# A change to a kernel

A Trainium2 kernel in Tile. Each change is traced through the code before it is run; then its result is given, and at the end why.

## The inputs

From the reference program:

~~~python
kernel_name = 'mk_conv_attn_hybrid_d4_conv_nhwc96_4543e3'
~~~

The reference program's inputs, by name, type and shape:

~~~text
x: float32 [4, 64, 64, 96]
L0_conv_in_proj_w: float32 [384, 96]
L0_conv_conv_w: float32 [192, 1, 3, 3]
L0_conv_conv_b: float32 [192]
L0_conv_x_proj_w: float32 [4, 38, 192]
L0_conv_dt_w: float32 [4, 192, 6]
L0_conv_dt_b: float32 [4, 192]
L0_conv_A_logs: float32 [768, 16]
L0_conv_Ds: float32 [768]
L0_conv_ln_w: float32 [192]
L0_conv_ln_b: float32 [192]
L0_conv_out_proj_w: float32 [96, 192]
L1_conv_in_proj_w: float32 [384, 96]
L1_conv_conv_w: float32 [192, 1, 3, 3]
L1_conv_conv_b: float32 [192]
L1_conv_x_proj_weight: float32 [4, 38, 192]
L1_conv_dt_projs_weight: float32 [4, 192, 6]
L1_conv_dt_projs_bias: float32 [4, 192]
L1_conv_A_logs: float32 [768, 16]
L1_conv_Ds: float32 [768]
L1_conv_ln_gamma: float32 [192]
L1_conv_ln_beta: float32 [192]
L1_conv_out_proj_w: float32 [96, 192]
L2_attn_Wqkv: float32 [96, 288]
L2_attn_bqkv: float32 [288]
L2_attn_Wff: float32 [96, 96]
L2_attn_bff: float32 [96]
L2_ffn_W1: float32 [384, 96]
L2_ffn_b1: float32 [384]
L2_ffn_W2: float32 [96, 384]
L2_ffn_b2: float32 [96]
L3_attn_Wqkv: float32 [96, 288]
L3_attn_bqkv: float32 [288]
L3_attn_Wff: float32 [96, 96]
L3_attn_bff: float32 [96]
L3_ffn_W1: float32 [384, 96]
L3_ffn_b1: float32 [384]
L3_ffn_W2: float32 [96, 384]
L3_ffn_b2: float32 [96]
~~~

## The kernel

This version passes the check below.

~~~python
from contextlib import ExitStack
import concourse.bass as bass
import concourse.tile as tile
from concourse import mybir
from concourse.masks import make_identity
from concourse._compat import with_exitstack
F32 = mybir.dt.float32
F16 = mybir.dt.float16
BF16 = mybir.dt.bfloat16
F8 = mybir.dt.float8e5
AF = mybir.ActivationFunctionType
ALU = mybir.AluOpType
C = 96
D = 192
N = 16
R = 6
K = 4
HW = 64
L = HW * HW
T = 512
NT = L // T
TB = 1024
NTB = L // TB
J = 3
NG = 2
GN = N // NG
MANUAL = {mybir.EngineType.PE, mybir.EngineType.DVE, mybir.EngineType.Activation, mybir.EngineType.Pool}
POOL_N = (1, 4, 7, 10, 13)
@with_exitstack
def kernel_body(ctx: ExitStack, tc: tile.TileContext, ins, out, layers=(0, 1, 2, 3)):
    nc = tc.nc
    NB = out.shape[0]
    wp = ctx.enter_context(tc.tile_pool(name="wp", bufs=1))
    big = ctx.enter_context(tc.tile_pool(name="big", bufs=1))
    sp = ctx.enter_context(tc.tile_pool(name="sp", bufs=1))
    ps = ctx.enter_context(tc.tile_pool(name="ps", bufs=1, space=bass.MemoryType.PSUM))
    dr = ctx.enter_context(tc.tile_pool(name="dr", bufs=1, space=bass.MemoryType.DRAM))
    def st(shape, dtype, tag, bufs, name=None):
        return sp.tile(shape, dtype, tag=tag, name=name or tag, bufs=bufs)
    def psB():
        return ps.tile([128, TB], F32, tag="psB", name="psB", bufs=2)
    def psY():
        return ps.tile([128, TB], F32, tag="psY", name="psY", bufs=1)
    def psM(shape):
        return ps.tile(shape, F32, tag="psM", name="psM", bufs=2)
    def rep(shape, name):
        return st(shape, F32, "rep", 11, name)
    def flow(shape, name, dtype=F32):
        return st(shape, dtype, "flow", 6, name)
    def raw(shape, name):
        return st(shape, F32, "raw", 1, name)
    def wide(shape, name):
        return st(shape, F32, "wide", 4, name)
    def thin(shape, name):
        return st(shape, F32, "thin", 3, name)
    def small(shape, name, dtype=F32):
        return st(shape, dtype, name, 2, name)
    ident = wp.tile([128, 128], F32, tag="ident", name="ident")
    make_identity(nc, ident)
    mhalf = wp.tile([128, 32], F32, tag="mhalf", name="mhalf")
    nc.vector.memset(mhalf, -0.5)
    gmat = wp.tile([C, C], F32, tag="gmat", name="gmat")
    nc.sync.dma_start(gmat, ins["c_gmat"])
    hmask = wp.tile([C, C], F32, tag="hmask", name="hmask")
    nc.sync.dma_start(hmask, ins["c_hmask"])
    m32 = thin([128, 32], "m32")
    nc.vector.tensor_add(m32, ident[:, 0:32], ident[:, 32:64])
    nc.vector.tensor_add(m32, m32, ident[:, 64:96])
    nc.vector.tensor_add(m32, m32, ident[:, 96:128])
    sel = wp.tile([96, N, 128], BF16, tag="sel", name="sel")
    for i in range(2):
        nc.vector.tensor_copy(
            sel[:, :, 64 * i : 64 * i + 64],
            m32[0:96, N * i : N * i + N].unsqueeze(2).broadcast_to([96, N, 64]),
        )
    def per_channel(name, cols, src, tag):
        t = wp.tile([128, J, cols], F32, tag=tag, name=tag)
        for i in range(2):
            nc.sync.dma_start(t[64 * i : 64 * i + 64], src.rearrange("(j c) k -> c j k", c=64))
        return t
    def scan_weights(li):
        p = f"L{li}_"
        a = wp.tile([128, K, J, N], F32, tag=p + "a", name=p + "a")
        for i in range(2):
            for k in range(K):
                nc.sync.dma_start(
                    a[64 * i : 64 * i + 64, k], ins[p + "alog"][k].rearrange("(j c) n -> c j n", c=64)
                )
        nc.scalar.activation(a, a, AF.Exp)
        nc.vector.tensor_scalar_mul(a, a, -1.0)
        return {"a": a, "dtb": per_channel("dtb", K, ins[p + "dtb"], p + "dtb")}
    W = {li: scan_weights(li) for li in layers if li < 2}
    def conv_weights(li):
        p = f"L{li}_"
        w = {"cb": per_channel("cb", 1, ins[p + "cb"], p + "cb")}
        wf = w["wf"] = st([C, 9, D], F32, "wf", 1)
        nc.sync.dma_start(wf, ins[p + "cw"].partition_broadcast(C))
        wx = thin([C, D], "wx")
        nc.sync.dma_start(wx, ins[p + "win"][:, 0:D])
        nc.vector.tensor_mul(wf, wf, wx.unsqueeze(1).broadcast_to([C, 9, D]))
        wz = w["wz"] = st([C, D], F32, "wz", 1)
        nc.sync.dma_start(wz, ins[p + "win"][:, D:])
        return w
    def tail_weights(li):
        p = f"L{li}_"
        lnw, lnb, ds = (per_channel(n, m, ins[p + n], p + n) for n, m in (("lnw", 1), ("lnb", 1), ("ds", K)))
        ow = thin([128, J, C], "ow")
        w1, w2 = (st([128, J, C], F32, n, 1) for n in ("w1", "w2"))
        dsum = small([128, J, 1], "dsum")
        dg = st([128, J, 128], F32, "dg", 1)
        for i in range(2):
            nc.sync.dma_start(ow[64 * i : 64 * i + 64], ins[p + "ow"].rearrange("(j c) o -> c j o", c=64))
        nc.vector.reduce_sum(dsum, ds, axis=mybir.AxisListType.X)
        for j in range(J):
            nc.vector.tensor_scalar_mul(w1[:, j, :], ow[:, j, :], lnw[:, j, :])
            nc.vector.tensor_scalar_mul(w2[:, j, :], ow[:, j, :], lnb[:, j, :])
            nc.vector.tensor_scalar_mul(dg[:, j, :], ident, dsum[:, j, :])
        return {"w1": w1, "w2": w2, "dg": dg}
    def mlp_weights():
        at = [li for li in layers if li >= 2]
        n = len(at)
        ff = st([C + 1, n, C], F32, "w1", 1, "ff")
        w1 = st([C, n, 4 * C], F8, "wz", 1, "w1q")
        w2 = st([128, n, 3, C], F8, "dg", 1, "w2q")
        b1f = small([128, n, 3], "b1f")
        b2f = st([128, n, C], F32, "w2", 1, "b2f")
        def quantized(q, src, shape):
            t = wide(shape, "wq")
            nc.sync.dma_start(t, src)
            nc.vector.tensor_copy(q, t, saturate=False)
        qkv = st([C + 1, n, 3 * C], F32, "wf", 1, "qkv")
        for a, li in enumerate(at):
            p = f"L{li}_"
            for t, name in ((qkv, "qkv"), (ff, "ff")):
                nc.sync.dma_start(t[0:C, a], ins[p + "w" + name])
                nc.sync.dma_start(t[C : C + 1, a], ins[p + "b" + name])
            quantized(w1[:, a], ins[p + "w1"], [C, 4 * C])
            quantized(w2[:, a], ins[p + "w2"].rearrange("(m p) c -> p m c", p=128), [128, 3, C])
            b1 = small([128, 3], "b1q", F8)
            quantized(b1, ins[p + "b1"], [128, 3])
            nc.vector.tensor_copy(b1f[:, a], b1)
            b2 = small([128, C], "b2q", F8)
            quantized(b2, ins[p + "b2"].partition_broadcast(128), [128, C])
            nc.vector.tensor_copy(b2f[:, a], b2)
        return {li: {"qkv": qkv[:, a], "ff": ff[:, a], "w1": w1[:, a], "w2": w2[:, a], "b1f": b1f[:, a], "b2f": b2f[:, a]}
                for a, li in enumerate(at)}
    def rsqrt(var, n, m, eps):
        t = small([n, m], f"rs{m}")
        nc.vector.tensor_scalar_add(t, var, eps)
        r = small([n, m], f"rstd{m}")
        nc.gpsimd.tensor_tensor(r, t, mhalf[0:n, 0:m], ALU.pow)
        return r
    def conv_pieces(w, xin, xc, zg, done):
        norms = []
        for i in range(2):
            stats = small([C, NT, 6], "gst")
            for t in range(NT):
                xb = thin([C, T], "xb")
                nc.sync.dma_start(xb, xin[i][:, t * T : (t + 1) * T])
                if t:
                    yield False
                nc.vector.bn_stats(stats[:, t, :], xb)
            mv = small([C, 2], "gmv")
            nc.vector.bn_aggr(mv, stats)
            yield False
            pm = psM([C, 1])
            nc.tensor.matmul(pm, gmat, mv[:, 0:1], start=True, stop=True)
            yield True
            mean = small([C, 1], "gmean")
            nc.vector.tensor_copy(mean, pm)
            dev = small([C, 1], "gdev")
            nc.vector.tensor_sub(dev, mv[:, 0:1], mean)
            nc.vector.tensor_mul(dev, dev, dev)
            nc.vector.tensor_add(dev, dev, mv[:, 1:2])
            yield False
            pv = psM([C, 1])
            nc.tensor.matmul(pv, gmat, dev, start=True, stop=True)
            yield True
            t = small([C, 1], "grs")
            nc.vector.tensor_scalar_add(t, pv, 1e-5)
            scale = small([C, 1], f"gscale{i}")
            nc.gpsimd.tensor_tensor(scale, t, mhalf[0:C, 0:1], ALU.pow)
            yield False
            shift = small([C, 1], f"gshift{i}")
            nc.vector.scalar_tensor_tensor(shift, mean, -1.0, scale, ALU.mult, ALU.mult)
            norms.append((scale, shift))
        rows = T // HW
        def load(t):
            pads = []
            for i in range(2):
                r0, r1 = t * rows - 1, (t + 1) * rows + 1
                lo, hi = max(r0, 0), min(r1, HW)
                pad = wide([C, rows + 2, HW + 2], "pad")
                nc.vector.memset(pad[:, :, 0:1], 0.0)
                nc.vector.memset(pad[:, :, HW + 1 : HW + 2], 0.0)
                if lo > r0:
                    nc.vector.memset(pad[:, 0, 1 : HW + 1], 0.0)
                if hi < r1:
                    nc.vector.memset(pad[:, rows + 1, 1 : HW + 1], 0.0)
                inner = pad[:, lo - r0 : hi - r0, 1 : HW + 1]
                nc.sync.dma_start(inner, xin[i][:, lo * HW : hi * HW].rearrange("p (r c) -> p r c", c=HW))
                pads.append((pad, inner))
            return pads
        coming = load(0)
        for t in range(NT):
            pads, coming = coming, None
            yield False
            for i in range(2):
                nc.scalar.activation(pads[i][1], pads[i][1], AF.Identity, bias=norms[i][1], scale=norms[i][0])
            yield False
            for j in range(J):
                px = psM([128, T])
                for tap in range(9):
                    for i in range(2):
                        nc.tensor.matmul(
                            px[64 * i : 64 * i + 64], w["wf"][:, tap, 64 * j : 64 * j + 64],
                            pads[i][0][:, tap // 3 : tap // 3 + rows, tap % 3 : tap % 3 + HW],
                            start=(tap == 0), stop=(tap == 8),
                        )
                    if tap % 3 == 2:
                        yield True
                xo = thin([128, T], "xo")
                nc.scalar.activation(xo, px, AF.Silu, bias=w["cb"][:, j, :])
                pz = psM([128, T])
                for i in range(2):
                    nc.tensor.matmul(
                        pz[64 * i : 64 * i + 64], w["wz"][:, 64 * j : 64 * j + 64],
                        pads[i][0][:, 1 : 1 + rows, 1 : 1 + HW], start=True, stop=True,
                    )
                zo = thin([128, T], "zo")
                nc.scalar.activation(zo, pz, AF.Silu)
                nc.sync.dma_start(xc[:, j, t * T : (t + 1) * T], xo)
                nc.sync.dma_start(zg[:, j, t * T : (t + 1) * T], zo)
                if j == J - 1 and t + 1 < NT:
                    coming = load(t + 1)
                if j == J - 1:
                    done[0] += 1
                yield False
    def tail_pieces(w, y, xc, zg, xin, xout, wide=wide, thin=thin, psM=psM):
        U = 256
        for t in range(L // U):
            tt = slice(t * U, (t + 1) * U)
            yu, xu, yt, zu = (wide([128, J, U], n) for n in ("yu", "xu", "yt", "zu"))
            yt = yt.rearrange("p j (q c) -> p (j q c)", q=2).rearrange("p (q j i c) -> p q j i c", q=2, j=J, i=2)
            nc.sync.dma_start(yu, y[:, :, tt])
            nc.sync.dma_start(xu, xc[:, :, tt])
            nc.sync.dma_start(zu, zg[:, :, tt])
            yield False
            stats = small([128, 2, 2, 6], "yst")
            for q in range(2):
                tok = slice(q * 128, (q + 1) * 128)
                pt = psM([128, 2, D])
                for j in range(J):
                    o = pt[:, :, 64 * j : 64 * j + 64]
                    nc.tensor.matmul(o, yu[:, j, tok], ident, start=True, stop=False)
                    nc.tensor.matmul(o, xu[:, j, tok], w["dg"][:, j, :], start=False, stop=True)
                yield True
                nc.scalar.copy(
                    yt[:, q].rearrange("p j i c -> p i j c"), pt.rearrange("p i (j c) -> p i j c", j=J)
                )
                for i in range(2):
                    nc.vector.bn_stats(stats[:, q, i, :], pt[:, i, :])
                yield False
            mv = small([128, 4, 2], "ymv")
            for q in range(2):
                for i in range(2):
                    nc.vector.bn_aggr(mv[:, 2 * q + i, :], stats[:, q, i, :])
            rstd = rsqrt(mv[:, :, 1], 128, 4, 1e-5)
            yield False
            nb = small([128, 4], "ynb")
            nc.vector.scalar_tensor_tensor(nb, mv[:, :, 0], -1.0, rstd, ALU.mult, ALU.mult)
            yield False
            for q in range(2):
                tok = slice(q * 128, (q + 1) * 128)
                at = slice(t * U + q * 128, t * U + (q + 1) * 128)
                xr = thin([C, 2, 128], "xr")
                for i in range(2):
                    nc.sync.dma_start(xr[:, i, :], xin[i][:, at])
                    c = 2 * q + i
                    nc.scalar.activation(
                        yt[:, q, :, i, :], yt[:, q, :, i, :], AF.Identity,
                        bias=nb[:, c : c + 1], scale=rstd[:, c : c + 1],
                    )
                yield False
                pn = psM([128, J, 128])
                for j in range(J):
                    nc.tensor.transpose(pn[:, j, :], yt[:, q, j].rearrange("p i c -> p (i c)"), ident)
                yield True
                gt = thin([128, J, 128], "gt")
                nc.vector.tensor_mul(gt, pn, zu[:, :, tok])
                yield False
                xo = thin([C, 2, 128], "xn")
                for i in range(2):
                    half = slice(64 * i, 64 * i + 64)
                    po = psM([C, 128])
                    nc.tensor.matmul(po, ident[0:C, 0:C], xr[:, i, :], start=True, stop=False)
                    for j in range(J):
                        nc.tensor.matmul(po, w["w1"][half, j, :], gt[half, j, :], start=False, stop=False)
                        nc.tensor.matmul(po, w["w2"][half, j, :], zu[half, j, tok], start=False, stop=(j == J - 1))
                    yield True
                    nc.scalar.copy(xo[:, i, :], po)
                    nc.sync.dma_start(xout[i][:, at], xo[:, i, :])
                    yield i == 0
    def pieces(li, k, t):
        if li == 0:
            if k in (0, 2):
                tt = t if k == 0 else NTB - 1 - t
                img = lambda v: v[:, tt * TB : (tt + 1) * TB]
                return img, [(lambda v: v if k == 0 else v[:, ::-1], lambda o: o)]
            cols = TB // HW
            tt = t if k == 1 else NTB - 1 - t
            img = lambda v: v.rearrange("p (h w) -> p h w", w=HW)[:, :, tt * cols : (tt + 1) * cols]
            def view(v):
                v = v.rearrange("p h w -> p w h")
                return v if k == 1 else v[:, ::-1, ::-1]
            return img, [(view, lambda o: o.rearrange("p (w h) -> p w h", h=HW))]
        img = lambda v: v[:, t * TB : (t + 1) * TB]
        if k == 0:
            return img, [(lambda v: v, lambda o: o)]
        s = 1 << k
        n = TB // (s * HW)
        def by_row(r):
            return (
                lambda v: v.rearrange("p (a i b j) -> p i a b j", i=s, j=s, b=HW // s)[:, r],
                lambda o: o.rearrange("p (a b i j) -> p i a b j", i=s, j=s, b=HW // s)[:, r],
            )
        def by_band(a):
            return (
                lambda v: v.rearrange("p (a i b j) -> p a b i j", i=s, j=s, b=HW // s)[:, a],
                lambda o: o.rearrange("p (a b i j) -> p a b i j", i=s, j=s, b=HW // s)[:, a],
            )
        return img, [by_row(r) for r in range(s)] if s < n else [by_band(a) for a in range(n)]
    def prepare(ph, k, t):
        li = phases[ph][0]
        img, views = pieces(li, k, t)
        p = {"views": views, "img": img}
        xs = p["dus"] = []
        if t == 0:
            xp = st([128, J, 76], F32, "xp", 1)
            nc.sync.dma_start(xp, ins[f"L{li}_xp"][k])
            dtw = st([76, J, 128], F32, "dtw", 1)
            nc.sync.dma_start(dtw[64:76], ins[f"L{li}_dtw"][k])
            order[0] = (xp, dtw)
        xp, dtw = order[0]
        for j in range(J):
            xt = st([128, TB], F32, "xs", 5)
            xs.append(xt)
            src_ = xcd[ph][:, j, :]
            if k == 0:
                nc.sync.dma_start(xt, img(src_))
                continue
            r = raw([128, TB], "xraw")
            rv = r
            if li == 0 and k in (1, 3):
                rv = r.rearrange("p (h w) -> p h w", h=HW)
            nc.sync.dma_start(rv, img(src_))
            if j < J - 1:
                yield p
            for src, dst in views:
                nc.scalar.copy(dst(xt), src(rv))
        yield p
        p["parts"] = parts = [st([96, TB], BF16, "spB", 2), st([96, TB], BF16, "spC", 1)]
        dts = raw([76, TB], "dts")
        halves = [slice(s * T, (s + 1) * T) for s in range(2)]
        for s in range(2):
            cut = st([64, 3, T], BF16, "cut", 1)
            rest = thin([64, T], "rest")
            pp = psM([76, T])
            for j in range(J):
                nc.tensor.matmul(pp, xp[:, j, :], xs[j][:, halves[s]], start=(j == 0), stop=(j == J - 1))
            yield p
            nc.scalar.copy(dts[64:76, halves[s]], pp[64:76])
            nc.scalar.copy(cut[:, 0, :], pp[0:64])
            yield p
            nc.vector.tensor_sub(rest, pp[0:64], cut[:, 0, :])
            nc.scalar.copy(cut[:, 1, :], rest)
            nc.gpsimd.tensor_sub(cut[:, 2, :], rest, cut[:, 1, :])
            for q in range(3):
                for v in range(2):
                    nc.sync.dma_start(
                        parts[v][32 * q : 32 * q + 32, halves[s]], cut[32 * v : 32 * v + 32, q, :]
                    )
            if s == 0:
                yield p
        pds = []
        def steps(at):
            pd = psM([128, T])
            nc.tensor.matmul(pd, dtw[64:76, at // 2, :], dts[64:76, halves[at % 2]], start=True, stop=True)
            pds.append(pd)
        p["deltas"] = deltas = [st([128, TB], F32, "delta", 4) for _ in range(J)]
        steps(0)
        steps(1)
        yield p
        for at in range(2 * J):
            nc.scalar.activation(
                deltas[at // 2][:, halves[at % 2]], pds[at], AF.Softplus,
                bias=W[li]["dtb"][:, at // 2, k : k + 1],
            )
            if at + 2 < 2 * J:
                steps(at + 2)
        yield p
        for j in range(J):
            nc.gpsimd.tensor_mul(xs[j], deltas[j], xs[j])
            yield p
    def spread(i):
        at, g, j, n = tiles[i]
        if j:
            return
        for v in (0, 1):
            if v == 0 and n not in POOL_N:
                continue
            r = reps[at, v, n] = rep([128, TB], "crep" if v else "brep")
            for s in range(2):
                ss = slice(s * T, (s + 1) * T)
                pc = psM([128, T])
                nc.tensor.matmul(pc, sel[:, n, :], made[at]["parts"][v][:, ss], start=True, stop=True)
                nc.scalar.copy(r[:, ss], pc)
    def begin(i):
        at, g, j, n = tiles[i]
        ph, k, t = blocks[at]
        pb = psB()
        pool = n in POOL_N
        f = flow([128, TB], "f")
        nc.scalar.activation(
            pb if pool else f, made[at]["deltas"][j], AF.Exp, scale=W[phases[ph][0]]["a"][:, k, j, n : n + 1]
        )
        if pool:
            nc.gpsimd.tensor_mul(f, made[at]["dus"][j], reps[at, 0, n])
        else:
            for s in range(2):
                ss = slice(s * T, (s + 1) * T)
                nc.tensor.matmul(pb[:, ss], sel[:, n, :], made[at]["parts"][0][:, ss], start=True, stop=True)
        scanned[i] = (pb, f)
    def product(i):
        at, g, j, n = tiles[i]
        if n not in POOL_N:
            nc.vector.tensor_mul(scanned[i][0], scanned[i][0], made[at]["dus"][j])
    def scan(i):
        at, g, j, n = tiles[i]
        pb, f = scanned[i]
        c = j * N + n
        t = blocks[at][2]
        a, bu = (pb, f) if n in POOL_N else (f, pb)
        nc.vector.tensor_tensor_scan(
            f, a, bu, 0.0 if t == 0 else states[at - 1][:, c : c + 1], ALU.mult, ALU.add
        )
        if t < NTB - 1:
            if at not in states:
                states[at] = st([128, J * N], F32, "state", 2)
            nc.scalar.copy(states[at][:, c : c + 1], f[:, TB - 1 : TB])
    def weigh(i):
        at, g, j, n = tiles[i]
        f = scanned[i][1]
        nc.gpsimd.tensor_mul(f, f, reps[at, 1, n])
    def gather(i):
        at, g, j, n = tiles[i]
        if n == g * GN:
            sums[at, g, j] = psY()
        py = sums[at, g, j]
        f = scanned.pop(i)[1]
        for s in range(2):
            ss = slice(s * T, (s + 1) * T)
            nc.tensor.matmul(py[:, ss], ident, f[:, ss], start=(n == g * GN), stop=(n == g * GN + GN - 1))
    def flush(i):
        at, g, j, n = tiles[i]
        ph, k, t = blocks[at]
        if (ph, j) not in y:
            y[ph, j] = big.tile([128, L], F32, tag=f"y{j}", name=f"y{j}")
        py = sums.pop((at, g, j))
        yb = made[at]["img"](y[ph, j])
        for src, dst in made[at]["views"]:
            yv = src(yb)
            if k == 0 and g == 0:
                nc.vector.tensor_copy(yv, dst(py))
            else:
                nc.vector.tensor_add(yv, dst(py), yv)
        if k == K - 1 and t == NTB - 1 and g == NG - 1:
            nc.sync.dma_start(yd[ph][:, j, :], y[ph, j])
    def token_norm(xt):
        mv = small([128, 32, 2], "tmv")
        for q in range(32):
            ts = small([128, 6], "tst")
            nc.vector.bn_stats(ts, xt[:, q, :])
            nc.vector.bn_aggr(mv[:, q, :], ts)
        return mv, rsqrt(mv[:, :, 1], 128, 32, 1e-5)
    def normed_block(xt, t, mv, rstd):
        pn = psB()[0:C, 0:T]
        for q in range(4):
            a = 4 * t + q
            tn = thin([128, C], "tn")
            nc.vector.tensor_scalar(
                tn, xt[:, a, :], mv[:, a, 0:1], rstd[:, a : a + 1], ALU.subtract, ALU.mult
            )
            nc.tensor.transpose(pn[:, q * 128 : (q + 1) * 128], tn, ident)
        return pn
    def attention(li, xt):
        w = W[li]
        mv, rstd = token_norm(xt)
        tnT = big.tile([C + 1, L], F32, tag="y1", name="tnT")
        nc.gpsimd.memset(tnT[C : C + 1, :], 1.0)
        pkv = psY()[0:C, 0:C]
        for t in range(NT):
            pn = normed_block(xt, t, mv, rstd)
            nc.scalar.copy(tnT[0:C, t * T : (t + 1) * T], pn)
            for q in range(4):
                a = 4 * t + q
                pk = psM([128, 2 * C])
                nc.tensor.matmul(pk, tnT[:, a * 128 : (a + 1) * 128], w["qkv"][:, C:], start=True, stop=True)
                kv = flow([128, 2 * C], "kv")
                nc.scalar.copy(kv, pk)
                nc.tensor.matmul(pkv, kv[:, 0:C], kv[:, C:], start=(a == 0), stop=(a == 31))
        kvm = thin([C, C], "kvm")
        nc.vector.tensor_mul(kvm, pkv, hmask)
        for t in range(NT):
            pq = psB()[0:C, 0:T]
            nc.tensor.matmul(pq, w["qkv"][:, 0:C], tnT[:, t * T : (t + 1) * T], start=True, stop=True)
            qT = flow([C, T], "qT")
            nc.scalar.copy(qT, pq)
            pv = psM([C, T])
            nc.tensor.matmul(pv, kvm, qT, start=True, stop=True)
            yT = flow([C + 1, T], "yT")
            nc.gpsimd.memset(yT[C : C + 1, :], 1.0)
            nc.scalar.copy(yT[0:C, :], pv)
            po = psM([128, 4, 128])
            for q in range(4):
                nc.tensor.matmul(po[:, q, 0:C], yT[:, q * 128 : (q + 1) * 128], w["ff"], start=True, stop=True)
            xb = xt[:, 4 * t : 4 * t + 4, :]
            nc.vector.tensor_add(xb, po[:, :, 0:C], xb)
    def feed_forward(li, xt):
        w = W[li]
        mv, rstd = token_norm(xt)
        for t in range(NT):
            pn = normed_block(xt, t, mv, rstd)
            tq = st([C, T], F8, "delta", 4, "tq")
            nc.vector.tensor_copy(tq, pn, saturate=False)
            hq = st([128, 3, T], F8, "delta", 4, "hq")
            for m in range(3):
                ph = psM([128, T])
                nc.tensor.matmul(ph, w["w1"][:, m * 128 : (m + 1) * 128], tq, start=True, stop=True)
                h16 = flow([128, T], "h16", F16)
                nc.scalar.copy(h16, ph)
                r16 = flow([128, T], "r16", F16)
                nc.vector.tensor_scalar(r16, h16, w["b1f"][:, m : m + 1], 0.0, ALU.add, ALU.max)
                nc.vector.tensor_copy(hq[:, m, :], r16, saturate=False)
            po = psY()[:, 0:T].rearrange("p (q c) -> p q c", c=128)
            for q in range(4):
                for m in range(3):
                    nc.tensor.matmul(
                        po[:, q, 0:C], hq[:, m, q * 128 : (q + 1) * 128], w["w2"][:, m, :],
                        start=(m == 0), stop=(m == 2),
                    )
            o16 = st([128, 4, C], F16, "xs", 5, "o16")
            nc.scalar.copy(o16, po[:, :, 0:C])
            ob = st([128, 4, C], F16, "xs", 5, "ob")
            nc.vector.tensor_add(ob, o16, w["b2f"].unsqueeze(1).broadcast_to([128, 4, C]))
            xb = xt[:, 4 * t : 4 * t + 4, :]
            nc.vector.tensor_add(xb, ob, xb)
    pairs = NB // 2
    phases = [(li, pair) for li in (0, 1) if li in layers for pair in range(pairs)]
    xcd, zgd, yd = (
        [dr.tile([128, J, L], F32, tag=f"{n}{ph}", name=f"{n}{ph}") for ph in range(len(phases))]
        for n in ("xcd", "zgd", "yd")
    )
    xd = {(li, b): dr.tile([C, L], F32, tag=f"xd{li}{b}", name=f"xd{li}{b}") for li in (0, 1) for b in range(NB)}
    xof = {b: ins["x"][b] for b in range(NB)}
    xins = []
    for li, pair in phases:
        two = (2 * pair, 2 * pair + 1)
        xins.append([xof[b] for b in two])
        xof.update({b: xd[li, b] for b in two})
    done = [[0] for _ in phases]
    cw, tw = {}, {}
    def conv(ph):
        li = phases[ph][0]
        if li not in cw:
            cw[li] = conv_weights(li)
        yield from conv_pieces(cw[li], xins[ph], xcd[ph], zgd[ph], done[ph])
    def tail(ph, **slots):
        li, pair = phases[ph]
        if li not in tw:
            tw[li] = tail_weights(li)
        yield from tail_pieces(
            tw[li], yd[ph], xcd[ph], zgd[ph], xins[ph], [xd[li, 2 * pair + i] for i in range(2)], **slots
        )
    def behind(ph):
        if ph == 0:
            yield from convs[0]
        if ph + 1 < len(phases) and ph == 0:
            yield from conv(1)
        if ph > 0:
            yield from tail(ph - 1)
            if ph + 1 < len(phases):
                yield from conv(ph + 1)
    blocks = [(ph, k, t) for ph in range(len(phases)) for k in range(K) for t in range(NTB)]
    tiles = [(at, g, j, n) for at in range(len(blocks)) for g in range(NG) for j in range(J)
             for n in range(g * GN, (g + 1) * GN)]
    per = NG * J * GN
    made, reps, sums, states, scanned, y, order = {}, {}, {}, {}, {}, {}, [None]
    end = len(tiles)
    LEAD = 31
    with tc.manual_schedule(engines=MANUAL):
        convs = [conv(0)]
        while done[0][0] < TB // T:
            next(convs[0])
        for made[0] in prepare(*blocks[0]):
            pass
        coming = aside = None
        holds = False
        for i in range(-4, end + 4):
            if 0 <= i + 4 < end:
                spread(i + 4)
            if 0 <= i + 2 < end:
                begin(i + 2)
            if 0 <= i < end:
                scan(i)
            if 0 <= i + 1 < end:
                product(i + 1)
            if 0 <= i < end:
                weigh(i)
            if 0 <= i - 2 < end:
                gather(i - 2)
            if 0 <= i - 3 < end and tiles[i - 3][3] % GN == GN - 1:
                flush(i - 3)
            at, place = divmod(i, per)
            if i < 0 or i >= end:
                continue
            ph = blocks[at][0]
            if place == 4 and at % (K * NTB) == 0:
                for _ in aside or ():
                    pass
                aside = behind(ph)
            if at + 1 < len(blocks) and place == LEAD:
                ph1, k1, t1 = blocks[at + 1]
                while holds:
                    holds = next(aside)
                need = (t1 + 1) * TB // T if k1 == 0 else NT
                while done[ph1][0] < need:
                    holds = next(aside)
                coming = prepare(*blocks[at + 1])
            if at + 1 < len(blocks) and place >= LEAD and coming is not None:
                p = next(coming, None)
                if p is None:
                    coming = None
                else:
                    made[at + 1] = p
            elif aside is not None:
                holds = next(aside, None)
                if holds is None:
                    aside = None
        for _ in aside or ():
            pass
    banks = []
    def bank(shape):
        if not banks:
            b = psB()
            banks.extend((b[:, 0:T], b[:, T:]))
        b = banks.pop()[0 : shape[0]]
        if len(shape) == 2:
            return b[:, 0 : shape[1]]
        return b[:, 0 : shape[1] * shape[2]].rearrange("p (a b) -> p a b", b=shape[2])
    for _ in tail(len(phases) - 1, wide=rep, thin=flow, psM=bank):
        pass
    W.update(mlp_weights())
    for b in range(NB):
        xt = big.tile([128, 32, C], F32, tag="y0", name="xt")
        for t in range(NT):
            xb = rep([C, T], "xb")
            nc.sync.dma_start(xb, xof[b][:, t * T : (t + 1) * T])
            pt = psM([128, 4, 128])
            for q in range(4):
                nc.tensor.transpose(pt[:, q, 0:C], xb[:, q * 128 : (q + 1) * 128], ident[0:C, 0:C])
            nc.scalar.copy(xt[:, 4 * t : 4 * t + 4, :], pt[:, :, 0:C])
        for li in (2, 3):
            if li in layers:
                attention(li, xt)
                feed_forward(li, xt)
        nc.sync.dma_start(out[b].rearrange("(a p) c -> p a c", p=128), xt)
def lay_out(inputs):
    import numpy as np
    a = {}
    x = np.asarray(inputs["x"])
    a["x"] = x.transpose(0, 3, 1, 2).reshape(x.shape[0], C, L)
    names = {
        0: ("x_proj_w", "dt_w", "dt_b", "ln_w", "ln_b"),
        1: ("x_proj_weight", "dt_projs_weight", "dt_projs_bias", "ln_gamma", "ln_beta"),
    }
    for li, (xp, dtw, dtb, lnw, lnb) in names.items():
        g = {k: np.asarray(inputs[f"L{li}_conv_{k}"]) for k in
             ("in_proj_w", "conv_w", "conv_b", xp, dtw, dtb, "A_logs", "Ds", lnw, lnb, "out_proj_w")}
        p = f"L{li}_"
        a[p + "win"] = g["in_proj_w"].T
        a[p + "cw"] = g["conv_w"].reshape(D, 9).T
        a[p + "cb"] = g["conv_b"].reshape(D, 1)
        px, pd = g[xp].reshape(K, R + 2 * N, J, 64), g[dtw].reshape(K, J, 64, R)
        both = np.zeros((K, 128, J, 76), np.float32)
        back = np.zeros((K, 12, J, 128), np.float32)
        for i in range(2):
            half = slice(64 * i, 64 * i + 64)
            both[:, half, :, 16 * i : 16 * i + 16] = px[:, R : R + N].transpose(0, 3, 2, 1)
            both[:, half, :, 32 + 16 * i : 48 + 16 * i] = px[:, R + N :].transpose(0, 3, 2, 1)
            both[:, half, :, 64 + R * i : 64 + R * (i + 1)] = px[:, :R].transpose(0, 3, 2, 1)
            back[:, R * i : R * (i + 1), :, half] = pd.transpose(0, 3, 1, 2)
        a[p + "xp"], a[p + "dtw"] = both, back
        a[p + "dtb"] = g[dtb].T
        a[p + "alog"] = g["A_logs"].reshape(K, D, N)
        a[p + "ds"] = g["Ds"].reshape(K, D).T
        a[p + "lnw"] = g[lnw].reshape(D, 1)
        a[p + "lnb"] = g[lnb].reshape(D, 1)
        a[p + "ow"] = g["out_proj_w"].T
    for li in (2, 3):
        p, q = f"L{li}_", f"L{li}_attn_"
        a[p + "wqkv"] = np.asarray(inputs[q + "Wqkv"])
        a[p + "bqkv"] = np.asarray(inputs[q + "bqkv"]).reshape(1, 3 * C)
        a[p + "wff"] = np.asarray(inputs[q + "Wff"])
        a[p + "bff"] = np.asarray(inputs[q + "bff"]).reshape(1, C)
        q = f"L{li}_ffn_"
        a[p + "w1"] = np.asarray(inputs[q + "W1"]).T
        a[p + "b1"] = np.asarray(inputs[q + "b1"]).reshape(3, 128).T
        a[p + "w2"] = np.asarray(inputs[q + "W2"]).T
        a[p + "b2"] = np.asarray(inputs[q + "b2"])
    a["c_gmat"] = np.kron(np.eye(C // 3), np.full((3, 3), 1.0 / 3.0)).astype(np.float32)
    a["c_hmask"] = np.kron(np.eye(C // 16), np.full((16, 16), 0.25)).astype(np.float32)
    return {k: np.ascontiguousarray(v) for k, v in a.items()}
def build(a, layers=(0, 1, 2, 3)):
    import concourse.bacc as bacc
    import numpy as np
    nc = bacc.Bacc("TRN2", target_bir_lowering=False, num_devices=1)
    arrays = {f"in_{k}": v for k, v in a.items()}
    aps = {
        k: nc.dram_tensor(f"in_{k}", v.shape, mybir.dt.from_np(v.dtype), kind="ExternalInput").ap()
        for k, v in a.items()
    }
    out = nc.dram_tensor("out_0", (a["x"].shape[0], L, C), F32, kind="ExternalOutput").ap()
    with tile.TileContext(nc) as tc:
        kernel_body(tc, aps, out, layers=layers)
    return nc, arrays
def kernel(**inputs):
    from concourse.bass_utils import run_bass_kernel_spmd as run
    a = lay_out(inputs)
    nc, arrays = build(a)
    r = run(nc, [arrays], core_ids=[0])
    return r.results[0]["out_0"].reshape(a["x"].shape[0], HW, HW, C)
~~~

## The check

Each version is built for the chip and then run in the instruction-level simulator with its race detector on. The run must end, and the outputs must be finite and agree with the reference within bounds. A version can fail by a data race, a semaphore race, a deadlock, NaN or inf, wrong values, a read of memory that it has not written, or a refusal by the build. The simulator fills memory that was never written with NaN and refuses most reads of bytes that still belong to an earlier tile. Tile gives a tile its slot at its first write; tiles of one tag take their slots in the order in which the code first writes them, while other ready work may be reordered; a deadlock over slots is found when the kernel is built.

## Change 1, to the kernel above

~~~diff
--- before.py
+++ after.py
@@ -241,7 +241,8 @@
         for t in range(L // U):
             tt = slice(t * U, (t + 1) * U)
             yu, xu, yt, zu = (wide([128, J, U], n) for n in ("yu", "xu", "yt", "zu"))
-            yt = yt.rearrange("p j (q c) -> p (j q c)", q=2).rearrange("p (q j i c) -> p q j i c", q=2, j=J, i=2)
+            yt = yt.rearrange("p j (q c) -> p (j q c)", q=2).rearrange("p (q i j c) -> p q i j c", q=2, i=2, j=J)
+            yn = yu.rearrange("p j c -> p (j c)").rearrange("p (q j i c) -> p q j i c", q=2, j=J, i=2)
             nc.sync.dma_start(yu, y[:, :, tt])
             nc.sync.dma_start(xu, xc[:, :, tt])
             nc.sync.dma_start(zu, zg[:, :, tt])
@@ -255,12 +256,10 @@
                     nc.tensor.matmul(o, yu[:, j, tok], ident, start=True, stop=False)
                     nc.tensor.matmul(o, xu[:, j, tok], w["dg"][:, j, :], start=False, stop=True)
                 yield True
-                nc.scalar.copy(
-                    yt[:, q].rearrange("p j i c -> p i j c"), pt.rearrange("p i (j c) -> p i j c", j=J)
-                )
+                nc.scalar.copy(yt[:, q], pt.rearrange("p i (j c) -> p i j c", j=J))
+                yield False
                 for i in range(2):
-                    nc.vector.bn_stats(stats[:, q, i, :], pt[:, i, :])
-                yield False
+                    nc.vector.bn_stats(stats[:, q, i, :], yt[:, q, i].rearrange("p j c -> p (j c)"))
             mv = small([128, 4, 2], "ymv")
             for q in range(2):
                 for i in range(2):
@@ -278,13 +277,13 @@
                     nc.sync.dma_start(xr[:, i, :], xin[i][:, at])
                     c = 2 * q + i
                     nc.scalar.activation(
-                        yt[:, q, :, i, :], yt[:, q, :, i, :], AF.Identity,
+                        yn[:, q, :, i, :], yt[:, q, i], AF.Identity,
                         bias=nb[:, c : c + 1], scale=rstd[:, c : c + 1],
                     )
                 yield False
                 pn = psM([128, J, 128])
                 for j in range(J):
-                    nc.tensor.transpose(pn[:, j, :], yt[:, q, j].rearrange("p i c -> p (i c)"), ident)
+                    nc.tensor.transpose(pn[:, j, :], yn[:, q, j].rearrange("p i c -> p (i c)"), ident)
                 yield True
                 gt = thin([128, J, 128], "gt")
                 nc.vector.tensor_mul(gt, pn, zu[:, :, tok])
@@ -333,75 +332,102 @@
     def prepare(ph, k, t):
         li = phases[ph][0]
         img, views = pieces(li, k, t)
-        p = {"views": views, "img": img}
-        xs = p["dus"] = []
-        if t == 0:
-            xp = st([128, J, 76], F32, "xp", 1)
-            nc.sync.dma_start(xp, ins[f"L{li}_xp"][k])
-            dtw = st([76, J, 128], F32, "dtw", 1)
-            nc.sync.dma_start(dtw[64:76], ins[f"L{li}_dtw"][k])
-            order[0] = (xp, dtw)
-        xp, dtw = order[0]
-        for j in range(J):
-            xt = st([128, TB], F32, "xs", 5)
-            xs.append(xt)
-            src_ = xcd[ph][:, j, :]
+        p = {"views": views, "img": img, "dus": [], "deltas": []}
+        xs, deltas = p["dus"], p["deltas"]
+        halves = [slice(s * T, (s + 1) * T) for s in range(2)]
+        raws, pps, cuts, rests, pds = [], [], [], [], []
+        held = {}
+        def weights():
+            if t == 0:
+                xp = st([128, J, 76], F32, "xp", 1)
+                nc.sync.dma_start(xp, ins[f"L{li}_xp"][k])
+                dtw = st([76, J, 128], F32, "dtw", 1)
+                nc.sync.dma_start(dtw[64:76], ins[f"L{li}_dtw"][k])
+                order[0] = (xp, dtw)
+        def load(j):
             if k == 0:
-                nc.sync.dma_start(xt, img(src_))
-                continue
+                xs.append(st([128, TB], F32, "xs", 5))
+                nc.sync.dma_start(xs[j], img(xcd[ph][:, j, :]))
+                return
             r = raw([128, TB], "xraw")
-            rv = r
             if li == 0 and k in (1, 3):
-                rv = r.rearrange("p (h w) -> p h w", h=HW)
-            nc.sync.dma_start(rv, img(src_))
-            if j < J - 1:
-                yield p
+                r = r.rearrange("p (h w) -> p h w", h=HW)
+            nc.sync.dma_start(r, img(xcd[ph][:, j, :]))
+            raws.append(r)
+        def permute(j):
+            xs.append(st([128, TB], F32, "xs", 5))
             for src, dst in views:
-                nc.scalar.copy(dst(xt), src(rv))
-        yield p
-        p["parts"] = parts = [st([96, TB], BF16, "spB", 2), st([96, TB], BF16, "spC", 1)]
-        dts = raw([76, TB], "dts")
-        halves = [slice(s * T, (s + 1) * T) for s in range(2)]
-        for s in range(2):
-            cut = st([64, 3, T], BF16, "cut", 1)
-            rest = thin([64, T], "rest")
-            pp = psM([76, T])
+                nc.scalar.copy(dst(xs[j]), src(raws[j]))
+        def project(s):
+            pps.append(psM([76, T]))
             for j in range(J):
-                nc.tensor.matmul(pp, xp[:, j, :], xs[j][:, halves[s]], start=(j == 0), stop=(j == J - 1))
-            yield p
-            nc.scalar.copy(dts[64:76, halves[s]], pp[64:76])
-            nc.scalar.copy(cut[:, 0, :], pp[0:64])
-            yield p
-            nc.vector.tensor_sub(rest, pp[0:64], cut[:, 0, :])
-            nc.scalar.copy(cut[:, 1, :], rest)
-            nc.gpsimd.tensor_sub(cut[:, 2, :], rest, cut[:, 1, :])
+                nc.tensor.matmul(
+                    pps[s], order[0][0][:, j, :], xs[j][:, halves[s]], start=(j == 0), stop=(j == J - 1)
+                )
+        def cut0(s):
+            if s == 0:
+                p["parts"] = [st([96, TB], BF16, "spB", 2), st([96, TB], BF16, "spC", 1)]
+                held["dts"] = raw([128, TB], "dts")
+                cuts.append(held["dts"][0:64].bitcast(BF16)[:, 0 : 3 * T].rearrange("p (q t) -> p q t", q=3))
+            else:
+                cuts.append(st([64, 3, T], BF16, "cut", 1))
+            nc.scalar.copy(held["dts"][64:76, halves[s]], pps[s][64:76])
+            nc.scalar.copy(cuts[s][:, 0, :], pps[s][0:64])
+        def cut1(s):
+            rests.append(thin([64, T], "rest"))
+            nc.vector.tensor_sub(rests[s], pps[s][0:64], cuts[s][:, 0, :])
+        def cut2(s):
+            nc.scalar.copy(cuts[s][:, 1, :], rests[s])
+        def cut3(s):
+            nc.gpsimd.tensor_sub(cuts[s][:, 2, :], rests[s], cuts[s][:, 1, :])
             for q in range(3):
                 for v in range(2):
                     nc.sync.dma_start(
-                        parts[v][32 * q : 32 * q + 32, halves[s]], cut[32 * v : 32 * v + 32, q, :]
+                        p["parts"][v][32 * q : 32 * q + 32, halves[s]], cuts[s][32 * v : 32 * v + 32, q, :]
                     )
-            if s == 0:
-                yield p
-        pds = []
-        def steps(at):
-            pd = psM([128, T])
-            nc.tensor.matmul(pd, dtw[64:76, at // 2, :], dts[64:76, halves[at % 2]], start=True, stop=True)
-            pds.append(pd)
-        p["deltas"] = deltas = [st([128, TB], F32, "delta", 4) for _ in range(J)]
-        steps(0)
-        steps(1)
-        yield p
-        for at in range(2 * J):
+        def steps(m):
+            pds.append(psM([128, T]))
+            nc.tensor.matmul(
+                pds[m], order[0][1][64:76, m // 2, :], held["dts"][64:76, halves[m % 2]], start=True, stop=True
+            )
+        def biased(m):
+            if m % 2 == 0:
+                deltas.append(st([128, TB], F32, "delta", 4))
             nc.scalar.activation(
-                deltas[at // 2][:, halves[at % 2]], pds[at], AF.Softplus,
-                bias=W[li]["dtb"][:, at // 2, k : k + 1],
+                deltas[m // 2][:, halves[m % 2]], pds[m], AF.Identity, bias=W[li]["dtb"][:, m // 2, k : k + 1]
             )
-            if at + 2 < 2 * J:
-                steps(at + 2)
-        yield p
+        def softplus():
+            for j in range(J):
+                nc.scalar.activation(deltas[j], deltas[j], AF.Softplus)
+        def inputs(j):
+            nc.gpsimd.tensor_mul(xs[j], deltas[j], xs[j])
+        plan = {}
+        def at(place, what, *arg):
+            plan.setdefault(place, []).append((what, *arg))
+        at(30, weights)
+        if k == 0:
+            for j in range(J):
+                at(31, load, j)
+        else:
+            at(10, load, 0)
+            at(14, permute, 0)
+            at(14, load, 1)
+            at(18, permute, 1)
+            at(18, load, 2)
+            at(32, permute, 2)
+        for s in range(2):
+            at(33 + s, project, s)
+            at(34 + s, cut0, s)
+            at(35 + s, cut1, s)
+            at(36 + s, cut2, s)
+            at(37 + s, cut3, s)
+        for m in range(2 * J):
+            at(36 + m, steps, m)
+            at(37 + m, biased, m)
+        at(42, softplus)
         for j in range(J):
-            nc.gpsimd.tensor_mul(xs[j], deltas[j], xs[j])
-            yield p
+            at(43 + j, inputs, j)
+        return p, plan
     def spread(i):
         at, g, j, n = tiles[i]
         if j:
@@ -597,58 +623,61 @@
     per = NG * J * GN
     made, reps, sums, states, scanned, y, order = {}, {}, {}, {}, {}, {}, [None]
     end = len(tiles)
-    LEAD = 31
+    FIRST, LAST = 33, 43
     with tc.manual_schedule(engines=MANUAL):
         convs = [conv(0)]
         while done[0][0] < TB // T:
             next(convs[0])
-        for made[0] in prepare(*blocks[0]):
-            pass
-        coming = aside = None
-        holds = False
+        made[0], plan = prepare(*blocks[0])
+        for place in sorted(plan):
+            for what, *arg in plan[place]:
+                what(*arg)
+        aside, holds = None, False
+        def advance():
+            nonlocal aside, holds
+            holds = next(aside, None) if aside is not None else None
+            if holds is None:
+                aside = None
         for i in range(-4, end + 4):
-            if 0 <= i + 4 < end:
-                spread(i + 4)
             if 0 <= i + 2 < end:
                 begin(i + 2)
             if 0 <= i < end:
                 scan(i)
+            if 0 <= i + 4 < end:
+                spread(i + 4)
             if 0 <= i + 1 < end:
                 product(i + 1)
             if 0 <= i < end:
                 weigh(i)
+            at, place = divmod(i, per)
+            if 0 <= i < end:
+                if place == 4 and at % (K * NTB) == 0:
+                    while aside is not None:
+                        advance()
+                    aside = behind(blocks[at][0])
+                plan = {}
+                if at + 1 < len(blocks):
+                    if place == 0:
+                        made[at + 1], nexts = prepare(*blocks[at + 1])
+                    plan = nexts
+                    ph1, k1, t1 = blocks[at + 1]
+                    if place == min(plan):
+                        need = (t1 + 1) * TB // T if k1 == 0 else NT
+                        while done[ph1][0] < need:
+                            advance()
+                    if place == FIRST - 1:
+                        while holds:
+                            advance()
+                for what, *arg in plan.get(place, ()):
+                    what(*arg)
+                if aside is not None and not (plan and FIRST - 1 <= place <= LAST):
+                    advance()
             if 0 <= i - 2 < end:
                 gather(i - 2)
             if 0 <= i - 3 < end and tiles[i - 3][3] % GN == GN - 1:
                 flush(i - 3)
-            at, place = divmod(i, per)
-            if i < 0 or i >= end:
-                continue
-            ph = blocks[at][0]
-            if place == 4 and at % (K * NTB) == 0:
-                for _ in aside or ():
-                    pass
-                aside = behind(ph)
-            if at + 1 < len(blocks) and place == LEAD:
-                ph1, k1, t1 = blocks[at + 1]
-                while holds:
-                    holds = next(aside)
-                need = (t1 + 1) * TB // T if k1 == 0 else NT
-                while done[ph1][0] < need:
-                    holds = next(aside)
-                coming = prepare(*blocks[at + 1])
-            if at + 1 < len(blocks) and place >= LEAD and coming is not None:
-                p = next(coming, None)
-                if p is None:
-                    coming = None
-                else:
-                    made[at + 1] = p
-            elif aside is not None:
-                holds = next(aside, None)
-                if holds is None:
-                    aside = None
-        for _ in aside or ():
-            pass
+        while aside is not None:
+            advance()
     banks = []
     def bank(shape):
         if not banks:
~~~

### Trace

1. The diff, hunk by hunk.
   - `tail_pieces`, views: `yt` is laid out "q i j c", and a new `yn` view covers the `yu` tile (tag wide, 4 slots).
   - `tail_pieces`, statistics: `bn_stats` reads `yt` in SBUF instead of `pt` in PSUM, after the `yield False`.
   - `tail_pieces`, normalisation: the activation writes `yn`, and the transposes read `yn`.
   - `prepare`: the generator becomes a plan keyed by place. It touches tags xp (1), dtw (1), raw (1), xs (5), spB (2), spC (1), cut (1), thin (3), psM (2) and delta (4). The first `cut` moves into `dts[0:64]`. Softplus becomes Identity+bias and then Softplus.
   - Main loop: `spread` follows `scan`. The plan and the aside run before `gather` and `flush`. The aside is paused at places 32..43.

2. Tail layout. `yn` is `yu` flattened to 768 floats, split q(2) j(3) i(2) c(64), and 2·3·2·64 = 768. The matmuls that read `yu[:, j, tok]` for both q are issued before the first activation, so the write to `yn` is an ordinary WAR that Tile orders. `yt[:, q, i]` is 3×64 contiguous, so "p j c -> p (j c)" is a plain 192-wide run. Values are kept: `yn[:, q, j]` holds i,c in 128 columns, as `yt` did. This closes.

3. The raw slot. For k≠0, `load 0` is at 10, `permute 0` then `load 1` at 14, `permute 1` then `load 2` at 18, and `permute 2` at 32. `dts` is first written at 34 in `cut0(0)`. Its last reads are `steps(5)` at 41 and the DMAs of `cut3(0)` at 37. The next load is at place 10 of the next block. The bitcast gives 2048 bf16 per partition, of which 1536 are used, on partitions 0..63; the dt rows sit on 64..75. No overlap.

4. xs and delta. `dus[0]` of the running block is last used by `product` of tile 31 at place 30, and the third new xs is written at 32 (31 by DMA for k=0, after place 30). The new deltas start at 37, 39 and 41. Old `delta[0]` is last read by `begin` at place 29 and `delta[1]` at 37, so four slots suffice. `biased(5)` and `softplus` are both at 42, with `biased` appended first. `inputs(0)` is at 43, and the first reader of the next `dus` is at 47. Closed.

5. psM (2 slots). `project(0)` at 33 and `project(1)` at 34 take both. `cut1(0)` at 35 ends the first and `steps(0)` is at 36. `cut1(1)` at 36 ends the second and `steps(1)` is at 37. Then `steps(m+2)` at 38+m follows `biased(m)` at 37+m. The aside holds none, because `while holds: advance()` runs at 32. `spread` takes psM again only at 44. Closed.

6. spC (1 slot). The last `spread` of the running block is at place 27 (tile 31). The new parts are written by DMA from 37. Closed. rep, flow and psB: `begin` keeps its place before `scan`, and `gather` being later in the same iteration leaves at most five `f` live against six slots.

7. thin (3 slots). `rests.append(thin([64, T], "rest"))` runs in `cut1(0)` at 35 and `cut1(1)` at 36. The last reader of `rests[0]` is `nc.gpsimd.tensor_sub(cuts[s][:, 2, :], rests[s], ...)` in `cut3(0)` at 37. So two rests are wanted at once, where the old code issued every reader of the first before it asked for the second. How many thin tiles can the paused aside hold?
   - Conv: in the norm loop, `xb` is live over a `yield False`, one tile. `xo` and `zo` are released by their own DMAs. 1+2 = 3 fits.
   - Tail: after the activation, `xr` is live, one tile. After `nc.vector.tensor_mul(gt, pn, zu...)` and its `yield False`, `xr` and `gt` are both live, and their readers are the `po` matmuls beyond that yield. 2+2 = 4 does not fit.

8. Does a fourth tile merely wait? Take the pause after `gt`, with slots `xr`, `gt`, `rests[0]`. `cut1(1)` on DVE at place 36 must wait for a release. `xr` and `gt` are released only by aside matmuls, and the aside resumes at 44. `rests[0]` is released by Pool `cut3(0)` at place 37. On Pool, `weigh(37)` is issued before the plan of place 37, so it precedes `cut3(0)`. `weigh(37)` reads the `f` that `scan(37)` writes on DVE, and `scan(37)` is issued after `cut1(1)` of place 36. DVE and Pool are both in `MANUAL`, so code order holds on each. The Trainium skill's PSUM page also describes these queues as in order. The chain is: `cut1(1)` waits for `cut3(0)`, behind `weigh(37)`, which waits for `scan(37)`, behind `cut1(1)`. This is a cycle.
   The aside's matmuls cannot break it either: PE also has `gather(37)` queued before them at place 39, and that needs `weigh(37)`.

9. Is that pause reached? Yields of one tail trip:
   - 1 F (loads); 2 T, 3 F; 4 T, 5 F; 6 F; 7 F.
   - q=0: 8 F (`xr`), 9 T, 10 F (`gt`), 11 T, 12 T, 13 T, 14 F.
   - q=1: 15 F (`xr`), 16 T, 17 F (`gt`), 18 T, 19 T, 20 T, 21 F.
   
   21 per trip, 16 trips. The dangerous pauses are 10 and 17.

10. Phase 1 starts at block 16. At place 4 the old aside is drained and `aside = behind(1)`, whose first part is `tail(0)`. `done[1]` is already 8 from the drained `conv(1)`, so the `need` loop adds no steps in blocks 16 to 18.
   - Block 16: places 4..31 give 28 advances; 28 mod 21 = 7, F, nothing thin is live. Passes. Places 44..47 bring 32.
   - Block 17: places 0..31 bring 64; 64 mod 21 = 1, F. Passes. Then 68.
   - Block 18: places 0..31 bring 100; 100 − 84 = 16, T, after the transposes of q=1. At place 32 `holds` is true, so one more advance gives 101, position 17: `gt` written, F. The aside pauses with `xr` and `gt` live.
   
   Block 18 has a successor, so its plan runs: `cut1(0)` at 35 takes the third slot, and `cut1(1)` at 36 finds none. `xn` of q=0 was already freed by its own stores, so it does not count.

11. Does phase 1 exist? `behind(0)` runs `conv(1)` before any tail, and `phases` takes `pairs = NB // 2` = 2 entries for each of layers 0 and 1 (x is [4, 64, 64, 96], and both are in the default `layers`), so the kernel has four phases, with both scan layers present. The advance counts contain no data-dependent term, so the pause is fixed at trace time.

12. Remaining places. `advance()` with `aside` None could spin, but every `need` is met by a live conv: in block 0 the aside is set at 4 and needed at 30. The last `flush` of a phase is at place 2 of the next, before the tail that starts at place 4. Both close.

13. Weighing: layout, psM, raw, xs and delta close. The thin tag does not. In block 18 four thin tiles are wanted from three slots, and the only release that could come is behind the waiting DVE instruction through `scan(37)` and `weigh(37)`. Both engines keep code order, so the cycle does not depend on timing, and it should be found when the kernel is built, before any value is computed. The forecast is a deadlock over slots.

Verdict before the run: it deadlocks (chance of passing: 4 in 100).

### Result

The version deadlocked.

~~~text
DeadlockException: Deadlock detected!
Tile qkv_56591 (needed by I-56592, InstDMACopy from kernel.py::135) is waiting for a slot of tag 'wf' of pool 'sp' (bufs=1); all of that tag's slots are held by wf_21768.
Tile dtw_16769 (needed by I-16770, InstDMACopy from kernel.py::345) is waiting for a slot of tag 'dtw' (without tag= or offset=, a tile's tag is its name) of pool 'sp' (bufs=1); all of that tag's slots are held by dtw_13198.
Tile xraw_16393 (needed by I-16394, InstDMACopy from kernel.py::355) is waiting for a slot of tag 'raw' of pool 'sp' (bufs=1); all of that tag's slots are held by dts_15944.
Tile xp_20396 (needed by I-20397, InstDMACopy from kernel.py::343) is waiting for a slot of tag 'xp' (without tag= or offset=, a tile's tag is its name) of pool 'sp' (bufs=1); all of that tag's slots are held by xp_16767.
Tile rest_15979 (needed by I-15980, InstTensorTensor from kernel.py::378) is waiting for a slot of tag 'thin' of pool 'sp' (bufs=3); all of that tag's slots are held by gt_15915, rest_15963, xr_15879.
Tile psB_15985 (needed by I-15988, InstMatmult from kernel.py::458) is waiting for a slot of tag 'psB' (without tag= or offset=, a tile's tag is its name) of pool 'ps' (bufs=2); all of that tag's slots are held by psB_15955, psB_15970.
If the tiles on a line above must be live at the same time, raise bufs= for their tag or give some of them another tag.
  line 769, in kernel: nc, arrays = build(a)
  line 763, in build: with tile.TileContext(nc) as tc:
~~~

## Trying a fix

Steps 7 to 10 found this. In the message, xr_15879, gt_15915 and rest_15963 hold all three thin slots, and rest_15979, needed by I-15980 at line 378, is the second rest. Moving cut1(1) behind cut3(0) removes step 8's backward wait.

~~~diff
--- before.py
+++ after.py
@@ -419,5 +419,5 @@
             at(33 + s, project, s)
             at(34 + s, cut0, s)
-            at(35 + s, cut1, s)
+            at(35 + 2 * s, cut1, s)
             at(36 + s, cut2, s)
             at(37 + s, cut3, s)
~~~

At place 37 the appended order is cut3(0), cut1(1), cut2(1), biased(0), steps(1). The rest_15979 slot now waits only on earlier code, and weigh(37) follows an already queued scan(37). psM still holds two: steps(0) takes pps[0]'s slot, and steps(1) comes after cut1(1). No space is added. The remaining risk is a later deadlock, a race or wrong values in the reordered plan or the tail, which the first fault would have hidden. Chance of passing: 85 in 100.

The patched version passed the check.

The run confirms that the order at place 37 removes the deadlock and that no hidden fault shows in this check; the patched version was not run on a chip. The patch cures the fault for the check. It gives up the one-place lead of `cut1(1)`, which no longer stands on DVE before `scan(37)`. The run does not test the change's hunks one by one, so none of them is proven alone.

## Why change 1 failed

The deciding rule is that a slot may be awaited only from an instruction whose release does not stand behind it. It comes from code order per engine under `tc.manual_schedule(engines=MANUAL)`, with slots taken at first write. Before the change, the pause after `gt` existed too, but every reader of the first `rest` was issued before the second was written, so two tail tiles and one rest fitted.

On a chip. The build stops while the instructions are being ordered, so no program exists and nothing reaches a chip.

The trace in hindsight. Steps 7 to 10 decided it. Recounted: 21 yields per trip; totals 28, 32, 64, 68, 100, then 101, which is position 17. The next `raw` tile after `dts_15944` is `xraw_16393`; this fits block 18, since block 19 (k=0) takes no `xraw` and block 20 (k=1) does, but it does not single that block out. The tags closed in steps 3 to 6 raise no fault in the patched version, which moves only `cut1(1)` from 36 to 37. Step 8 rested on how `MANUAL` orders engines, whose code is not printed; both results agree with it.

To carry over. When a change splits interleaved work so that two tiles of a shared tag overlap, add the tiles held by the paused generator at each yield where it can stop. Then follow the releasing instruction through each in-order engine queue to see whether it stands behind the waiting one.
